# Tensor-engine filler matmuls, earlier second-half bias offsets, and reordered Pool work around the W1 remainders

A Trainium2 kernel in raw Bass, reviewed for correctness before it was run.

## The reference

~~~python
import numpy as np
import jax
import jax.numpy as jnp
def _softmax(x, axis=-1):
    return jax.nn.softmax(x, axis=axis)
def _gelu(x):
    return jax.nn.gelu(x, approximate=True)
def _silu(x):
    return jax.nn.silu(x)
def _sigmoid(x):
    return jax.nn.sigmoid(x)
def _layernorm(x, axis=-1, eps=1e-05):
    m = jnp.mean(x, axis=axis, keepdims=True)
    v = jnp.var(x, axis=axis, keepdims=True)
    return (x - m) / jnp.sqrt(v + eps)
def _scatter_add(tgt, idx, src, axis=0):
    return tgt.at[idx].add(src)
def _segment_sum(src, seg, n):
    return jax.ops.segment_sum(src, seg, n)
kernel_name = 'mk_metaformer_d1_conv_nchw256_r4_3e5cf8'
def setup_inputs(seed: int=0):
    np.random.seed(seed)
    _w = jnp.asarray
    def _rec_inputs():
        import jax
        import jax.numpy as jnp
        _gk = jax.random.key(seed)
        x = -0.0002928 + 1 * jax.random.normal(jax.random.fold_in(_gk, 1), (4, 64, 16, 16), jnp.float32)
        return x
    x = _rec_inputs()
    def _L0_conv_setup():
        import jax, jax.numpy as jnp
        import numpy as np
        B, C, H, W = (4, 64, 16, 16)
        D = 16
        key = jax.random.key(seed)
        ks = jax.random.split(key, 7)
        s_in = 1.0 / np.sqrt(C)
        return {'x': jax.random.normal(ks[0], (B, C, H, W), dtype=jnp.float32), 'wq': jax.random.uniform(ks[1], (D, C), jnp.float32, -s_in, s_in), 'bq': jax.random.uniform(ks[2], (D,), jnp.float32, -s_in, s_in), 'wk': jax.random.uniform(ks[3], (D, C), jnp.float32, -s_in, s_in), 'bk': jax.random.uniform(ks[4], (D,), jnp.float32, -s_in, s_in), 'wv': jax.random.uniform(ks[5], (C, C), jnp.float32, -s_in, s_in), 'bv': jax.random.uniform(ks[6], (C,), jnp.float32, -s_in, s_in)}
    _L0_conv_all = _L0_conv_setup()
    _L0_conv_in = {k: v for k, v in _L0_conv_all.items() if k in ('wq', 'bq', 'wk', 'bk', 'wv', 'bv')}
    del _L0_conv_all
    def _L0_ffn_setup():
        import jax, jax.numpy as jnp
        import numpy as np
        TOP_K = 2
        LN_EPS = 1e-05
        key = jax.random.key(seed)
        ks = jax.random.split(key, 8)
        B, S, D, E, H = (16, 256, 64, 8, 256)
        x = jax.random.normal(ks[0], (B, S, D), dtype=jnp.float32)
        Wr = jax.random.normal(ks[1], (D, E), dtype=jnp.float32) * 0.1
        br = jnp.zeros((E,), dtype=jnp.float32)
        ln_g = jnp.ones((E, D), dtype=jnp.float32)
        ln_b = jnp.zeros((E, D), dtype=jnp.float32)
        W1 = jax.random.normal(ks[2], (E, D, H), dtype=jnp.float32) * (1.0 / np.sqrt(D))
        b1 = jnp.zeros((E, H), dtype=jnp.float32)
        W2 = jax.random.normal(ks[3], (E, H, D), dtype=jnp.float32) * (1.0 / np.sqrt(H))
        b2 = jnp.zeros((E, D), dtype=jnp.float32)
        return {'x': x, 'Wr': Wr, 'br': br, 'ln_g': ln_g, 'ln_b': ln_b, 'W1': W1, 'b1': b1, 'W2': W2, 'b2': b2}
    _L0_ffn_all = _L0_ffn_setup()
    _L0_ffn_in = {k: v for k, v in _L0_ffn_all.items() if k in ('Wr', 'br', 'ln_g', 'ln_b', 'W1', 'b1', 'W2', 'b2')}
    del _L0_ffn_all
    return {'x': x, 'L0_conv_wq': _L0_conv_in['wq'], 'L0_conv_bq': _L0_conv_in['bq'], 'L0_conv_wk': _L0_conv_in['wk'], 'L0_conv_bk': _L0_conv_in['bk'], 'L0_conv_wv': _L0_conv_in['wv'], 'L0_conv_bv': _L0_conv_in['bv'], 'L0_ffn_Wr': _L0_ffn_in['Wr'], 'L0_ffn_br': _L0_ffn_in['br'], 'L0_ffn_ln_g': _L0_ffn_in['ln_g'], 'L0_ffn_ln_b': _L0_ffn_in['ln_b'], 'L0_ffn_W1': _L0_ffn_in['W1'], 'L0_ffn_b1': _L0_ffn_in['b1'], 'L0_ffn_W2': _L0_ffn_in['W2'], 'L0_ffn_b2': _L0_ffn_in['b2']}
def reference(x, L0_conv_wq, L0_conv_bq, L0_conv_wk, L0_conv_bk, L0_conv_wv, L0_conv_bv, L0_ffn_Wr, L0_ffn_br, L0_ffn_ln_g, L0_ffn_ln_b, L0_ffn_W1, L0_ffn_b1, L0_ffn_W2, L0_ffn_b2):
    import jax
    import jax.numpy as jnp
    def _L0_conv_ref(x, wq, bq, wk, bk, wv, bv):
        import jax, jax.numpy as jnp
        import numpy as np
        B, C, H, W = (4, 64, 16, 16)
        D = 16
        b, c, h, w = x.shape
        xf = x.reshape(b, c, h * w)
        q = jnp.einsum('dc,bcn->bnd', wq, xf) + bq
        k = jnp.einsum('dc,bcn->bdn', wk, xf) + bk[:, None]
        v = jnp.einsum('oc,bcn->bon', wv, xf) + bv[:, None]
        attn = jax.nn.softmax(jnp.einsum('bnd,bdm->bnm', q, k), axis=-1)
        out = jnp.einsum('bcm,bnm->bcn', v, attn)
        return out.reshape(b, c, h, w)
    def _L0_ffn_ref(x, Wr, br, ln_g, ln_b, W1, b1, W2, b2):
        import jax, jax.numpy as jnp
        import numpy as np
        TOP_K = 2
        LN_EPS = 1e-05
        B, S, D = x.shape
        N = B * S
        xt = x.reshape(N, D)
        logits = xt @ Wr + br
        probs = jax.nn.softmax(logits, axis=-1)
        top_p, top_idx = jax.lax.top_k(probs, TOP_K)
        weights = top_p / top_p.sum(axis=-1, keepdims=True)
        mu = xt.mean(axis=-1, keepdims=True)
        var = ((xt - mu) ** 2).mean(axis=-1, keepdims=True)
        xn = (xt - mu) * jax.lax.rsqrt(var + LN_EPS)
        xe = xn[None, :, :] * ln_g[:, None, :] + ln_b[:, None, :]
        h = jax.nn.gelu(jnp.einsum('end,edh->enh', xe, W1) + b1[:, None, :], approximate=False)
        y = jnp.einsum('enh,ehd->end', h, W2) + b2[:, None, :]
        y_tok = jnp.transpose(y, (1, 0, 2))
        sel = jnp.take_along_axis(y_tok, top_idx[:, :, None], axis=1)
        out = (weights[:, :, None] * sel).sum(axis=1)
        return out.reshape(B, S, D)
    def _gn(v, G=32, eps=1e-05):
        B_, C_, H_, W_ = v.shape
        g = v.reshape(B_, G, C_ // G, H_, W_)
        m = jnp.mean(g, axis=(2, 3, 4), keepdims=True)
        s = jnp.var(g, axis=(2, 3, 4), keepdims=True)
        return ((g - m) / jnp.sqrt(s + eps)).reshape(v.shape)
    def _ln_c(v, eps=1e-06):
        m = jnp.mean(v, axis=1, keepdims=True)
        s = jnp.var(v, axis=1, keepdims=True)
        return (v - m) / jnp.sqrt(s + eps)
    def _ln_t(v, eps=1e-05):
        m = jnp.mean(v, axis=-1, keepdims=True)
        s = jnp.var(v, axis=-1, keepdims=True)
        return (v - m) / jnp.sqrt(s + eps)
    def _to_tokens(v):
        B_, C_, H_, W_ = v.shape
        return v.reshape(B_, C_, H_ * W_).transpose(0, 2, 1)
    def _from_tokens(t, like):
        B_, C_, H_, W_ = like.shape
        return t.transpose(0, 2, 1).reshape(B_, C_, H_, W_)
    x = x + _L0_conv_ref(_ln_c(x), L0_conv_wq, L0_conv_bq, L0_conv_wk, L0_conv_bk, L0_conv_wv, L0_conv_bv)
    t = _to_tokens(x)
    t = t + _L0_ffn_ref(_ln_t(t), L0_ffn_Wr, L0_ffn_br, L0_ffn_ln_g, L0_ffn_ln_b, L0_ffn_W1, L0_ffn_b1, L0_ffn_W2, L0_ffn_b2)
    x = _from_tokens(t, x)
    return x
_drawn_inputs = setup_inputs
def setup_inputs(seed=0):
    import zlib
    import numpy as np
    out = dict(_drawn_inputs(seed))
    spreads = {'L0_ffn_br': (0.0, 0.1),
     'L0_ffn_ln_g': (1.0, 0.2),
     'L0_ffn_ln_b': (0.0, 0.1),
     'L0_ffn_b1': (0.0, 0.1),
     'L0_ffn_b2': (0.0, 0.1)}
    factors = {}
    for name, (base, spread) in spreads.items():
        noise = np.random.default_rng([zlib.crc32(name.encode()), seed]).standard_normal(out[name].shape)
        drawn = base * np.exp(spread * noise) if base else spread * noise
        out[name] = jnp.asarray(drawn.astype(out[name].dtype))
    for name, factor in factors.items():
        out[name] = (out[name] * factor).astype(out[name].dtype)
    return out
~~~

## The kernel before

This version passed the check below.

~~~python
from contextlib import ExitStack
import concourse.bass as bass
from concourse import mybir
F32 = mybir.dt.float32
F16 = mybir.dt.float16
U32 = mybir.dt.uint32
ALU = mybir.AluOpType
ACT = mybir.ActivationFunctionType
AX_X = mybir.AxisListType.X
P = 128
IMAGES, C, PIX = 4, 64, 256
D = 16
E, HID = 8, 256
HALVES = 2
IMG = IMAGES // HALVES
TOK = IMG * PIX
TILES = TOK // P
PT = PIX // P
J = HID // P
UNITS = E * J
CA = C + 1
DB = 32
QK = 3 * DB
EPS_C, EPS_T = 1e-6, 1e-5
F1_AT, LOGITS_AT = 2, (2, 4)
ROUTE_AT = (2, 7)
TANH_AT = (6, 11)
SXA = 2.0 ** 4
SWA = 2.0 ** 4
SS = (SXA * SWA) ** 2
SX = 2.0 ** 8
SW = 2.0 ** 8
SG = 2.0 ** -8
WARM = 12
RING = 8
ZB, YB = 4, 4
GB = 4
A_WQ, A_WK, A_WV, A_WR, A_BV, A_BQ, A_BK, A_END = 0, QK, 2 * QK, 2 * QK + C, 2 * QK + C + E, \
    2 * QK + 2 * C + E, 2 * QK + 2 * C + E + 1, 2 * QK + 2 * C + E + 2
F_G, F_B, F_B1, F_BR, F_END = 0, E, 2 * E, 2 * E + UNITS, 3 * E + UNITS
LAG = 6
SUB_END, SUM_END = 29, 14
GLAG = 1
def cast_on_act(g):
    return g % 8 in (0, 3, 6)
def sub_on_pool(g):
    return g % 8 in (1, 4, 7) and g < SUB_END
def sum_on_pool(s):
    return s < SUM_END
def gated_before(g):
    return max(0, (g - LAG - GLAG) // J)
def count(which, g):
    return sum(1 for i in range(g + 1) if which(i))
def build_block(nc, x, attn_w, ffn_w, w1, w2, b2, out):
    with ExitStack() as ctx:
        def sb(name, shape, dt=F32):
            return ctx.enter_context(nc.sbuf_tensor(name, shape, dt))
        def sem(name):
            return ctx.enter_context(nc.semaphore(name))
        banks = ctx.enter_context(nc.psum_tensor("banks", [P, 8, 512], F32))
        BK = [[banks[:, 4 * h + i, :] for i in range(4)] for h in range(HALVES)]
        ps_xn = [BK[h][1] for h in range(HALVES)]
        ps_q = [BK[h][2] for h in range(HALVES)]
        ps_k = [BK[h][3] for h in range(HALVES)]
        ps_V = [BK[h][0][:, 0:TILES * C].rearrange("p (t c) -> p t c", t=TILES) for h in range(HALVES)]
        ps_S = [[BK[h][1 + i].rearrange("p (t m) -> p t m", t=PT) for i in range(IMG)] for h in range(HALVES)]
        ps_PT = [[BK[h][(3, 0)[i]] for i in range(IMG)] for h in range(HALVES)]
        ps_O = [BK[h][1].rearrange("p (t c) -> p t c", t=TILES) for h in range(HALVES)]
        ps_b1 = [BK[1][1 - i][:, 0:UNITS // 2] for i in range(2)]
        ps_F = [BK[h][2] for h in range(HALVES)]
        ps_L = [BK[h][3][:, 0:TILES * E].rearrange("p (t e) -> p t e", t=TILES) for h in range(HALVES)]
        ps_z = [BK[h][i] for h in range(HALVES) for i in (1, 2)]
        ps_y = [BK[h][i][:, 0:TILES * C].rearrange("p (t c) -> p t c", t=TILES)
                for h in range(HALVES) for i in (0, 3)]
        X = sb("X", [P, IMAGES * PT, C])
        PA = sb("PA", [P, A_END])
        PF = sb("PF", [P, F_END])
        WA = sb("WA", [P, A_BV], F16)
        gS = sb("gS", [P, E])
        b1S = sb("b1S", [P, UNITS])
        B2F = sb("B2F", [C, E, C])
        B2S = sb("B2S", [C, E, C], F16)
        ones = sb("ones", [C, P], F16)
        BA = sb("BA", [QK, 2])
        warm = sb("warm", [1, 1])
        W1F = sb("W1F", [P, E, J, P])
        W1G = sb("W1G", [P, E, J, P])
        W1S = sb("W1S", [P, E, J, P], F16)
        W2F = sb("W2F", [P, UNITS, C])
        W2G = sb("W2G", [P, UNITS, C])
        W2S = sb("W2S", [P, 2, UNITS, C], F16)
        ident = sb("ident", [P, P])
        iota = sb("iota", [P, E])
        half = sb("half", [P, TILES])
        zeros = sb("zeros", [P, TOK], F16)
        def both(name, shape, dt=F32):
            return [sb(f"{name}{h}", shape, dt) for h in range(HALVES)]
        st = both("st", [P, TILES, 6])
        mv = both("mv", [P, TILES, 2])
        base1 = both("base1", [P, TILES])
        rs1 = both("rs1", [P, TILES])
        XC = both("XC", [P, TILES, C])
        X1 = both("X1", [P, TILES, 2, C])
        X1H = both("X1H", [P, TOK], F16)
        X1L = both("X1L", [P, TOK], F16)
        QS = both("QS", [QK, TOK], F16)
        KS = both("KS", [QK, TOK], F16)
        XV = both("XV", [P, TILES, C])
        VH = both("VH", [P, TILES, CA], F16)
        VL = both("VL", [P, TILES, CA], F16)
        peak = both("peak", [P, TILES])
        nmax = both("nmax", [P, TILES])
        PR = both("PR", [P, TILES, PIX])
        PTH = both("PTH", [P, IMG, PT, PIX], F16)
        PTL = both("PTL", [P, IMG, PT, PIX], F16)
        rsum = both("rsum", [P, TILES])
        T = both("T", [P, TILES, C])
        st2 = both("st2", [P, TILES, 6])
        mv2 = both("mv2", [P, TILES, 2])
        base2 = both("base2", [P, 2, TILES])
        rs2 = both("rs2", [P, 2, TILES])
        TC = both("TC", [P, TILES, C])
        X2 = both("X2", [P, TILES, 2, C])
        XH = both("XH", [P, TOK], F16)
        XL = both("XL", [P, TOK], F16)
        inv2 = both("inv2", [P, TILES])
        ratio = both("ratio", [P, TILES])
        LG = both("LG", [P, TILES, E])
        top = both("top", [P, TILES, 8])
        topi = both("topi", [P, TILES, 8], U32)
        topf = both("topf", [P, TILES, 2])
        gap = both("gap", [P, TILES])
        th = both("th", [P, TILES])
        wab = both("wab", [P, 2, TILES])
        hot = both("hot", [P, 2, TILES, E])
        gate = both("gate", [P, TILES, E])
        part = both("part", [P, 2, TILES, E])
        acc = both("acc", [P, TILES, C])
        gated = sb("gated", [P, GB, TILES, C])
        H32 = sb("H32", [P, RING, TOK])
        HH = sb("HH", [P, RING, TOK], F16)
        HL = sb("HL", [P, RING, TOK], F16)
        x_in = [sem(f"x_in{h}") for h in range(HALVES)]
        attn_in = sem("attn_in")
        ffn_in = sem("ffn_in")
        w1_in = [sem(f"w1_in{i}") for i in range(2)]
        w2_in = sem("w2_in")
        out_done = [sem(f"out_done{h}") for h in range(HALVES)]
        pool_step = sem("pool_step")
        ident_ready = sem("ident_ready")
        half_ready = sem("half_ready")
        zeros_ready = sem("zeros_ready")
        ones_ready = sem("ones_ready")
        iota_ready = sem("iota_ready")
        vec_step = sem("vec_step")
        WA_hi = sem("WA_hi")
        WA_ready = sem("WA_ready")
        gS_ready = sem("gS_ready")
        b1_ps = sem("b1_ps")
        b1_ready = sem("b1_ready")
        b2_in = sem("b2_in")
        b2_hi = sem("b2_hi")
        b2_ready = sem("b2_ready")
        BA_ready = sem("BA_ready")
        W1_scaled = sem("W1_scaled")
        W1_hi = sem("W1_hi")
        W1_ready = sem("W1_ready")
        W2_scaled = sem("W2_scaled")
        W2_hi = sem("W2_hi")
        W2_ready = sem("W2_ready")
        var1_ready = sem("var1_ready")
        rs1_ready = sem("rs1_ready")
        xc_ready = sem("xc_ready")
        t_ready = sem("t_ready")
        tc_ready = sem("tc_ready")
        x1_ready = sem("x1_ready")
        xn_ps = sem("xn_ps")
        X1H_ready = sem("X1H_ready")
        X1L_ready = sem("X1L_ready")
        q_ps = sem("q_ps")
        k_ps = sem("k_ps")
        V_ps = sem("V_ps")
        q_hi = sem("q_hi")
        k_hi = sem("k_hi")
        q_ready = sem("q_ready")
        k_ready = sem("k_ready")
        V_hi = sem("V_hi")
        V_ready = sem("V_ready")
        S_ps = sem("S_ps")
        peak_ready = sem("peak_ready")
        xv_ready = sem("xv_ready")
        nmax_ready = sem("nmax_ready")
        prob_ready = sem("prob_ready")
        PT_ps = sem("PT_ps")
        PT_hi = sem("PT_hi")
        PT_ready = sem("PT_ready")
        O_ps = sem("O_ps")
        var2_ready = sem("var2_ready")
        rs2_ready = sem("rs2_ready")
        rs2b_ready = sem("rs2b_ready")
        x2_ready = sem("x2_ready")
        F_ps = sem("F_ps")
        XH_ready = sem("XH_ready")
        XL_ready = sem("XL_ready")
        L_ps = sem("L_ps")
        gap_ready = sem("gap_ready")
        th_ready = sem("th_ready")
        gate_ready = sem("gate_ready")
        logits_ready = sem("logits_ready")
        top_ready = sem("top_ready")
        topf_ready = sem("topf_ready")
        wab_ready = sem("wab_ready")
        z_ready = sem("z_ready")
        h32_ready = sem("h32_ready")
        hh_act = sem("hh_act")
        hh_dve = sem("hh_dve")
        hl_pool = sem("hl_pool")
        hl_dve = sem("hl_dve")
        layer2_done = sem("layer2_done")
        y_used = sem("y_used")
        summed = sem("summed")
        block = ctx.enter_context(nc.Block())
        def wait_hh(eng, g):
            if cast_on_act(g):
                eng.wait_ge(hh_act, count(cast_on_act, g))
            else:
                eng.wait_ge(hh_dve, g + 1 - count(cast_on_act, g))
        def wait_hl(eng, g):
            if sub_on_pool(g):
                eng.wait_ge(hl_pool, count(sub_on_pool, g))
            else:
                eng.wait_ge(hl_dve, g + 1 - count(sub_on_pool, g))
        @block.sync
        def _(sp):
            sp.dma_start(X[:, 0:TILES, :], x[:, 0:TILES, :]).then_inc(x_in[0], 16)
            sp.dma_start(X[:, TILES:2 * TILES, :], x[:, TILES:2 * TILES, :]).then_inc(x_in[1], 16)
            sp.dma_start(PA[:, :], attn_w).then_inc(attn_in, 16)
            sp.dma_start(PF[:, :], ffn_w).then_inc(ffn_in, 16)
            sp.dma_start(W1F[:, 0:2, :, :], w1[:, 0:2, :, :]).then_inc(w1_in[0], 16)
            sp.dma_start(W2F[:, :, :], w2).then_inc(w2_in, 16)
            sp.dma_start(W1F[:, 2:E, :, :], w1[:, 2:E, :, :]).then_inc(w1_in[1], 16)
            sp.dma_start(B2F[:, :, :], b2).then_inc(b2_in, 16)
            for h in range(HALVES):
                sp.wait_ge(summed, E * (h + 1))
                sp.dma_start(out[:, TILES * h:TILES * h + TILES, :], acc[h][:, :, :]).then_inc(out_done[h], 16)
            for h in range(HALVES):
                sp.wait_ge(out_done[h], 16)
        @block.gpsimd
        def _(pool):
            nc.gpsimd.memset(zeros[:, :], 0.0).then_inc(zeros_ready, 1)
            nc.gpsimd.memset(half[:, :], -0.5).then_inc(half_ready, 1)
            nc.gpsimd.memset(ident[:, :], 0.0).then_inc(pool_step, 1)
            pool.wait_ge(pool_step, 1)
            nc.gpsimd.affine_select(out=ident[:, :], in_=ident[:, :], compare_op=ALU.not_equal, fill=1.0,
                                    base=0, pattern=[[-1, P]], channel_multiplier=1)\
                .then_inc(ident_ready, 1)
            for h in range(HALVES):
                nc.gpsimd.memset(VH[h][:, :, C:CA], SXA * SWA)
                nc.gpsimd.memset(VL[h][:, :, C:CA], 0.0)
            nc.gpsimd.memset(ones[:, :], 1.0).then_inc(ones_ready, 1)
            for h in range(HALVES):
                pool.wait_ge(var1_ready, h + 1)
                pool.wait_ge(half_ready, 1)
                nc.gpsimd.tensor_tensor(rs1[h][:, :], base1[h][:, :], half[:, :], ALU.pow)\
                    .then_inc(rs1_ready, 1)
            for e in range(E):
                last = nc.gpsimd.memset(iota[:, e:e + 1], float(e))
            last.then_inc(iota_ready, 1)
            def scale_w1(q):
                pool.wait_ge(w1_in[min(q, 1)], 16)
                pool.wait_ge(gS_ready, 1)
                es = slice(2 * q, 2 * q + 2)
                nc.gpsimd.tensor_tensor(W1G[:, es, :, :].rearrange("p e j m -> p e (j m)"),
                                        W1F[:, es, :, :].rearrange("p e j m -> p e (j m)"),
                                        gS[:, es].unsqueeze(2).broadcast_to([P, 2, HID]),
                                        ALU.mult).then_inc(W1_scaled, 1)
            def rest_w1(q):
                pool.wait_ge(W1_hi, q + 1)
                pool.wait_ge(W1_scaled, min(q + 2, 4))
                es = slice(2 * q, 2 * q + 2)
                nc.gpsimd.tensor_tensor(W1S[C:P, es, :, :], W1G[C:P, es, :, :], W1S[C:P, es, :, :],
                                        ALU.subtract).then_inc(W1_ready, 1)
            def negate_peaks(h, i):
                pool.wait_ge(peak_ready, IMG * h + i + 1)
                im = slice(PT * i, PT * i + PT)
                nc.gpsimd.tensor_scalar(nmax[h][:, im], peak[h][:, im], -1.0 / SS, None, ALU.mult)\
                    .then_inc(nmax_ready, 1)
            scale_w1(0)
            scale_w1(1)
            rest_w1(0)
            pool.wait_ge(W1_ready, 1)
            negate_peaks(0, 0)
            negate_peaks(0, 1)
            scale_w1(2)
            rest_w1(1)
            pool.wait_ge(W1_ready, 2)
            negate_peaks(1, 0)
            negate_peaks(1, 1)
            for h in range(HALVES):
                nc.gpsimd.tensor_tensor(XV[h][:, :, :], X[:, TILES * h:TILES * h + TILES, :],
                                        PA[:, A_BV:A_BV + C].unsqueeze(1).broadcast_to([P, TILES, C]),
                                        ALU.add).then_inc(xv_ready, 1)
            scale_w1(3)
            def second_pow(h, k, done):
                pool.wait_ge(var2_ready, h + 1)
                nc.gpsimd.tensor_tensor(rs2[h][:, k, :], base2[h][:, k, :], half[:, :], ALU.pow)\
                    .then_inc(done, 1)
            second_pow(0, 0, rs2_ready)
            pool.wait_ge(W2_hi, 1)
            nc.gpsimd.tensor_tensor(W2S[:, 1, :, :], W2G[:, :, :], W2S[:, 0, :, :], ALU.subtract)\
                .then_inc(W2_ready, 1)
            second_pow(1, 0, rs2_ready)
            second_pow(0, 1, rs2b_ready)
            second_pow(1, 1, rs2b_ready)
            pool.wait_ge(rs2b_ready, HALVES)
            rest_w1(2)
            rest_w1(3)
            pool.wait_ge(W1_ready, 4)
            def sum_y(s):
                if sum_on_pool(s):
                    h = s // E
                    pool.wait_ge(y_used, s + 1)
                    if s % E > 0:
                        pool.wait_ge(summed, s)
                    before = T[h] if s % E == 0 else acc[h]
                    nc.gpsimd.tensor_tensor(acc[h][:, :, :], before[:, :, :], gated[:, s % GB, :, :], ALU.add)\
                        .then_inc(summed, 1)
            for g in range(HALVES * UNITS):
                if sub_on_pool(g):
                    r = g % RING
                    pool.wait_ge(h32_ready, g + 1)
                    wait_hh(pool, g)
                    if g >= RING:
                        pool.wait_ge(layer2_done, g - RING + 1)
                    nc.gpsimd.tensor_tensor(HL[:, r, :], H32[:, r, :], HH[:, r, :], ALU.subtract)\
                        .then_inc(hl_pool, 1)
                for s in range(gated_before(g), gated_before(g + 1)):
                    sum_y(s)
            for s in range(gated_before(HALVES * UNITS), HALVES * E):
                sum_y(s)
        @block.scalar
        def _(act):
            act.wait_ge(attn_in, 16)
            nc.scalar.mul(WA[:, :], PA[:, 0:A_BV], SWA).then_inc(WA_hi, 1)
            for h in range(HALVES):
                act.wait_ge(xn_ps, h + 1)
                nc.scalar.copy(X1H[h][:, :], ps_xn[h]).then_inc(X1H_ready, 1)
            def split_w1(q):
                act.wait_ge(W1_scaled, q + 1)
                nc.scalar.copy(W1S[:, 2 * q:2 * q + 2, :, :], W1G[:, 2 * q:2 * q + 2, :, :]).then_inc(W1_hi, 1)
            act.wait_ge(b2_in, 16)
            nc.scalar.mul(B2S[:, :, :], B2F[:, :, :], SW).then_inc(b2_hi, 1)
            act.wait_ge(BA_ready, 1)
            for h in range(HALVES):
                act.wait_ge(q_ps, h + 1)
                nc.scalar.activation(QS[h][:, :], ps_q[h][0:QK, :], ACT.Identity, bias=BA[:, 0:1])\
                    .then_inc(q_hi, 1)
                act.wait_ge(k_ps, h + 1)
                nc.scalar.activation(KS[h][:, :], ps_k[h][0:QK, :], ACT.Identity, bias=BA[:, 1:2])\
                    .then_inc(k_hi, 1)
            def exps(h, i):
                act.wait_ge(nmax_ready, IMG * h + i + 1)
                for t in range(PT):
                    k = PT * i + t
                    last = nc.scalar.activation(PR[h][:, k, :], ps_S[h][i][:, t, :], ACT.Exp,
                                                bias=nmax[h][:, k:k + 1], scale=1.0 / SS)
                last.then_inc(prob_ready, 1)
            def round_probs(h, i):
                act.wait_ge(PT_ps, IMG * h + i + 1)
                nc.scalar.copy(PTH[h][:, i, :, :], ps_PT[h][i].rearrange("p (t n) -> p t n", t=PT))\
                    .then_inc(PT_hi, 1)
            def round_values(h):
                act.wait_ge(V_ps, h + 1)
                nc.scalar.copy(VH[h][:, :, 0:C], ps_V[h]).then_inc(V_hi, 1)
            round_values(0)
            split_w1(0)
            act.wait_ge(w2_in, 16)
            nc.scalar.mul(W2G[:, :, :], W2F[:, :, :], SW).then_inc(W2_scaled, 1)
            exps(0, 0)
            exps(0, 1)
            round_values(1)
            split_w1(1)
            exps(1, 0)
            round_probs(0, 0)
            exps(1, 1)
            round_probs(0, 1)
            round_probs(1, 0)
            round_probs(1, 1)
            act.wait_ge(W2_scaled, 1)
            nc.scalar.copy(W2S[:, 0, :, :], W2G[:, :, :]).then_inc(W2_hi, 1)
            nc.scalar.activation(warm[:, :], half[0:1, 0:1], ACT.Gelu)
            split_w1(2)
            split_w1(3)
            def round_x(h):
                act.wait_ge(F_ps, h + 1)
                nc.scalar.copy(XH[h][:, :], ps_F[h]).then_inc(XH_ready, 1)
            round_x(0)
            for g in range(HALVES * UNITS):
                u, r = g % UNITS, g % RING
                if g == 1:
                    round_x(1)
                for h in range(HALVES):
                    if g == TANH_AT[h]:
                        act.wait_ge(gap_ready, h + 1)
                        nc.scalar.activation(th[h][:, :], gap[h][:, :], ACT.Tanh, scale=0.5)\
                            .then_inc(th_ready, 1)
                if g in (0, UNITS // 2):
                    act.wait_ge(b1_ready, g // (UNITS // 2) + 1)
                act.wait_ge(z_ready, g + 1)
                if g >= RING:
                    wait_hl(act, g - RING)
                    act.wait_ge(layer2_done, g - RING + 1)
                if cast_on_act(g):
                    nc.scalar.activation(HH[:, r, :], ps_z[g % ZB], ACT.Gelu, bias=b1S[:, u:u + 1],
                                         scale=1.0 / (SX * SW)).then_inc(hh_act, 1)
                nc.scalar.activation(H32[:, r, :], ps_z[g % ZB], ACT.Gelu, bias=b1S[:, u:u + 1],
                                     scale=1.0 / (SX * SW)).then_inc(h32_ready, 1)
        @block.vector
        def _(dve):
            chain = [0]
            def step(ins):
                chain[0] += 1
                ins.then_inc(vec_step, 1)
                dve.wait_ge(vec_step, chain[0])
            def stats(src, s6, m2):
                for t in range(TILES):
                    last = nc.vector.bn_stats(s6[:, t, :], src[:, t, :])
                step(last)
                for t in range(TILES):
                    last = nc.vector.bn_aggr(m2[:, t, :], s6[:, t, :])
                step(last)
            def center(out, src, m2):
                return nc.vector.tensor_tensor(out[:, :, :], src, m2[:, :, 0:1].broadcast_to([P, TILES, C]),
                                        ALU.subtract)
            def scale_twice(out, src, rs):
                return nc.vector.tensor_tensor(out[:, :, :, :],
                                               src[:, :, :].unsqueeze(2).broadcast_to([P, TILES, 2, C]),
                                               rs.unsqueeze(2).unsqueeze(3).broadcast_to([P, TILES, 2, C]),
                                               ALU.mult)
            for h in range(HALVES):
                dve.wait_ge(x_in[h], 16)
                stats(X[:, TILES * h:TILES * h + TILES, :], st[h], mv[h])
                nc.vector.tensor_scalar(base1[h][:, :], mv[h][:, :, 1], EPS_C, SXA ** -2, ALU.add, ALU.mult)\
                    .then_inc(var1_ready, 1)
            for h in range(HALVES):
                center(XC[h], X[:, TILES * h:TILES * h + TILES, :], mv[h]).then_inc(xc_ready, 1)
                dve.wait_ge(xc_ready, h + 1)
                dve.wait_ge(rs1_ready, h + 1)
                scale_twice(X1[h], XC[h], rs1[h][:, :]).then_inc(x1_ready, 1)
            dve.wait_ge(WA_hi, 1)
            nc.vector.scalar_tensor_tensor(out=WA[C:P, :], in0=PA[C:P, 0:A_BV], scalar=SWA, in1=WA[C:P, :],
                                           op0=ALU.mult, op1=ALU.subtract).then_inc(WA_ready, 1)
            nc.vector.tensor_scalar(BA[:, :], PA[0:QK, A_BQ:A_BQ + 2], SXA * SWA, None, ALU.mult)\
                .then_inc(BA_ready, 1)
            dve.wait_ge(ffn_in, 16)
            nc.vector.tensor_scalar(gS[:, :], PF[:, F_G:F_G + E], SW, None, ALU.mult).then_inc(gS_ready, 1)
            for h in range(HALVES):
                dve.wait_ge(X1H_ready, h + 1)
                nc.vector.tensor_tensor(X1L[h][:, :], ps_xn[h], X1H[h][:, :], ALU.subtract).then_inc(X1L_ready, 1)
            dve.wait_ge(b2_hi, 1)
            nc.vector.scalar_tensor_tensor(out=B2S[DB:C, :, :], in0=B2F[DB:C, :, :], scalar=SW,
                                           in1=B2S[DB:C, :, :], op0=ALU.mult, op1=ALU.subtract)\
                .then_inc(b2_ready, 1)
            dve.wait_ge(BA_ready, 1)
            def rest_qk(h):
                dve.wait_ge(q_hi, h + 1)
                nc.vector.scalar_tensor_tensor(out=QS[h][DB:2 * DB, :], in0=ps_q[h][DB:2 * DB, :],
                                               scalar=BA[DB:2 * DB, 0:1], in1=QS[h][DB:2 * DB, :],
                                               op0=ALU.add, op1=ALU.subtract).then_inc(q_ready, 1)
                dve.wait_ge(k_hi, h + 1)
                nc.vector.scalar_tensor_tensor(out=KS[h][2 * DB:QK, :], in0=ps_k[h][2 * DB:QK, :],
                                               scalar=BA[2 * DB:QK, 1:2], in1=KS[h][2 * DB:QK, :],
                                               op0=ALU.add, op1=ALU.subtract).then_inc(k_ready, 1)
            def take_offsets(i):
                dve.wait_ge(b1_ps, i + 1)
                us = slice(UNITS // 2 * i, UNITS // 2 * (i + 1))
                nc.vector.tensor_tensor(b1S[:, us], ps_b1[i], PF[:, F_B1 + us.start:F_B1 + us.stop],
                                        ALU.add).then_inc(b1_ready, 1)
            def peaks(h, i):
                dve.wait_ge(S_ps, IMG * h + i + 1)
                nc.vector.tensor_reduce(peak[h][:, PT * i:PT * i + PT], ps_S[h][i], AX_X, ALU.max)\
                    .then_inc(peak_ready, 1)
            def rest_values(h):
                dve.wait_ge(V_hi, h + 1)
                nc.vector.tensor_tensor(VL[h][:, :, 0:C], ps_V[h], VH[h][:, :, 0:C], ALU.subtract)\
                    .then_inc(V_ready, 1)
            def rest_probs(h, i):
                dve.wait_ge(PT_hi, IMG * h + i + 1)
                nc.vector.tensor_tensor(PTL[h][:, i, :, :], ps_PT[h][i].rearrange("p (t n) -> p t n", t=PT),
                                        PTH[h][:, i, :, :], ALU.subtract).then_inc(PT_ready, 1)
            def sum_tokens(h):
                dve.wait_ge(O_ps, h + 1)
                dve.wait_ge(xv_ready, h + 1)
                step(nc.vector.reciprocal(rsum[h][:, :], ps_O[h][:, :, C]))
                for t in range(TILES):
                    last = nc.vector.scalar_tensor_tensor(out=T[h][:, t, :], in0=ps_O[h][:, t, 0:C],
                                                          scalar=rsum[h][:, t:t + 1], in1=XV[h][:, t, :],
                                                          op0=ALU.mult, op1=ALU.add)
                last.then_inc(t_ready, 1)
            def second_stats(h):
                dve.wait_ge(t_ready, h + 1)
                stats(T[h], st2[h], mv2[h])
                nc.vector.tensor_scalar(base2[h][:, 0, :], mv2[h][:, :, 1], (1.0 + EPS_T) / SX ** 2,
                                        (EPS_T / SX) ** 2, ALU.mult, ALU.add)
                nc.vector.tensor_scalar(base2[h][:, 1, :], mv2[h][:, :, 1], EPS_T, None, ALU.add)\
                    .then_inc(var2_ready, 1)
                center(TC[h], T[h][:, :, :], mv2[h]).then_inc(tc_ready, 1)
            def second_norm(h):
                dve.wait_ge(tc_ready, h + 1)
                dve.wait_ge(rs2_ready, h + 1)
                scale_twice(X2[h], TC[h], rs2[h][:, 0, :]).then_inc(x2_ready, 1)
            def rest_x(h):
                dve.wait_ge(XH_ready, h + 1)
                nc.vector.tensor_tensor(XL[h][:, :], ps_F[h], XH[h][:, :], ALU.subtract).then_inc(XL_ready, 1)
            rest_qk(0)
            rest_qk(1)
            peaks(0, 0)
            peaks(0, 1)
            take_offsets(0)
            rest_values(0)
            peaks(1, 0)
            peaks(1, 1)
            rest_values(1)
            rest_probs(0, 0)
            rest_probs(0, 1)
            rest_probs(1, 0)
            rest_probs(1, 1)
            sum_tokens(0)
            second_stats(0)
            sum_tokens(1)
            second_norm(0)
            second_stats(1)
            rest_x(0)
            second_norm(1)
            def route(h, stage):
                if stage == 0:
                    dve.wait_ge(rs2b_ready, h + 1)
                    step(nc.vector.reciprocal(inv2[h][:, :], rs2[h][:, 0, :]))
                    step(nc.vector.scalar_tensor_tensor(out=ratio[h][:, :], in0=rs2[h][:, 1, :],
                                                        scalar=1.0 / SWA, in1=inv2[h][:, :],
                                                        op0=ALU.mult, op1=ALU.mult))
                    dve.wait_ge(L_ps, h + 1)
                    for t in range(TILES):
                        last = nc.vector.scalar_tensor_tensor(out=LG[h][:, t, :], in0=ps_L[h][:, t, :],
                                                              scalar=ratio[h][:, t:t + 1],
                                                              in1=PF[:, F_BR:F_BR + E],
                                                              op0=ALU.mult, op1=ALU.add)
                    last.then_inc(logits_ready, 1)
                elif stage == 1:
                    dve.wait_ge(logits_ready, h + 1)
                    for t in range(TILES):
                        last = nc.vector.max(top[h][:, t, :], LG[h][:, t, :])
                    last.then_inc(top_ready, 1)
                elif stage == 2:
                    dve.wait_ge(top_ready, h + 1)
                    nc.vector.tensor_tensor(gap[h][:, :], top[h][:, :, 0], top[h][:, :, 1], ALU.subtract)\
                        .then_inc(gap_ready, 1)
                    for t in range(TILES):
                        last = nc.vector.max_index(topi[h][:, t, :], top[h][:, t, :], LG[h][:, t, :])
                    step(last)
                    nc.vector.tensor_copy(topf[h][:, :, :], topi[h][:, :, 0:2]).then_inc(topf_ready, 1)
                elif stage == 3:
                    dve.wait_ge(iota_ready, 1)
                    dve.wait_ge(topf_ready, h + 1)
                    for k in range(2):
                        nc.vector.tensor_tensor(hot[h][:, k, :, :],
                                                iota[:, :].unsqueeze(1).broadcast_to([P, TILES, E]),
                                                topf[h][:, :, k:k + 1].broadcast_to([P, TILES, E]),
                                                ALU.is_equal)
                    dve.wait_ge(th_ready, h + 1)
                    for k in range(2):
                        last = nc.vector.tensor_scalar(wab[h][:, k, :], th[h][:, :], (0.5 - k) * SG, 0.5 * SG,
                                                       ALU.mult, ALU.add)
                    last.then_inc(wab_ready, 1)
                elif stage == 4:
                    dve.wait_ge(wab_ready, h + 1)
                    for k in range(2):
                        last = nc.vector.tensor_tensor(part[h][:, k, :, :], hot[h][:, k, :, :],
                                                       wab[h][:, k, :].unsqueeze(2)
                                                       .broadcast_to([P, TILES, E]), ALU.mult)
                    step(last)
                    nc.vector.tensor_tensor(gate[h][:, :, :], part[h][:, 0, :, :], part[h][:, 1, :, :],
                                            ALU.add).then_inc(gate_ready, 1)
            def gate_y(s):
                h, e = s // E, s % E
                dve.wait_ge(layer2_done, J * (s + 1))
                if e == 0:
                    dve.wait_ge(gate_ready, h + 1)
                if s >= GB:
                    dve.wait_ge(summed, s - GB + 1)
                nc.vector.tensor_tensor(gated[:, s % GB, :, :], ps_y[s % YB],
                                        gate[h][:, :, e:e + 1].broadcast_to([P, TILES, C]), ALU.mult)\
                    .then_inc(y_used, 1)
                if not sum_on_pool(s):
                    dve.wait_ge(y_used, s + 1)
                    dve.wait_ge(summed, s)
                    nc.vector.tensor_tensor(acc[h][:, :, :], acc[h][:, :, :], gated[:, s % GB, :, :], ALU.add)\
                        .then_inc(summed, 1)
            for g in range(HALVES * UNITS):
                r = g % RING
                if g == 1:
                    rest_x(1)
                if g == 3:
                    take_offsets(1)
                for h in range(HALVES):
                    if 0 <= g - ROUTE_AT[h] < 5:
                        route(h, g - ROUTE_AT[h])
                for s in range(gated_before(g), gated_before(g + 1)):
                    gate_y(s)
                if not (cast_on_act(g) and sub_on_pool(g)):
                    dve.wait_ge(h32_ready, g + 1)
                if not cast_on_act(g):
                    nc.vector.tensor_copy(HH[:, r, :], H32[:, r, :]).then_inc(hh_dve, 1)
                if not sub_on_pool(g):
                    wait_hh(dve, g)
                    if g >= RING:
                        dve.wait_ge(layer2_done, g - RING + 1)
                    nc.vector.tensor_tensor(HL[:, r, :], H32[:, r, :], HH[:, r, :], ALU.subtract)\
                        .then_inc(hl_dve, 1)
            for s in range(gated_before(HALVES * UNITS), HALVES * E):
                gate_y(s)
        @block.tensor
        def _(pe):
            pe.wait_ge(zeros_ready, 1)
            for n in range(WARM):
                nc.tensor.matmul(BK[0][0], zeros[:, 0:P], zeros[:, :], start=True, stop=True)
            pe.wait_ge(ident_ready, 1)
            for h in range(HALVES):
                pe.wait_ge(x1_ready, h + 1)
                for t in range(TILES):
                    last = nc.tensor.transpose(ps_xn[h][:, P * t:P * t + P],
                                               X1[h][:, t, :, :].rearrange("p k c -> p (k c)"), ident[:, :])
                last.then_inc(xn_ps, 1)
            def two_parts(dst, weights, part_h, part_l):
                for n, part in enumerate((part_h, part_l)):
                    last = nc.tensor.matmul(dst, part, weights, start=(n == 0), stop=(n == 1))
                return last
            pe.wait_ge(WA_ready, 1)
            for h in range(HALVES):
                for n, (part, ready) in enumerate(((X1H, X1H_ready), (X1L, X1L_ready))):
                    pe.wait_ge(ready, h + 1)
                    for ps, w, done in ((ps_q, A_WQ, q_ps), (ps_k, A_WK, k_ps)):
                        last = nc.tensor.matmul(ps[h][0:QK, :], WA[:, w:w + QK], part[h][:, :],
                                                start=(n == 0), stop=(n == 1))
                        if n == 1:
                            last.then_inc(done, 1)
                for t in range(TILES):
                    ts = slice(P * t, P * t + P)
                    last = two_parts(ps_V[h][:, t, :], WA[:, A_WV:A_WV + C], X1H[h][:, ts], X1L[h][:, ts])
                last.then_inc(V_ps, 1)
            pe.wait_ge(ffn_in, 16)
            def offsets(u):
                i, c = divmod(u, UNITS // 2)
                pe.wait_ge(w1_in[0 if u < 2 * J else 1], 16)
                last = nc.tensor.matmul(ps_b1[i][:, c:c + 1], W1F[:, u // J, u % J, :],
                                        PF[:, F_B + u // J:F_B + u // J + 1], start=True, stop=True)
                if c == UNITS // 2 - 1:
                    last.then_inc(b1_ps, 1)
            def scores(h, i):
                pe.wait_ge(q_ready, h + 1)
                pe.wait_ge(k_ready, h + 1)
                for t in range(PT):
                    k = PT * i + t
                    last = nc.tensor.matmul(ps_S[h][i][:, t, :], QS[h][:, P * k:P * k + P],
                                            KS[h][:, PIX * i:PIX * i + PIX], start=True, stop=True)
                last.then_inc(S_ps, 1)
            def turn_probs(h, i):
                pe.wait_ge(prob_ready, IMG * h + i + 1)
                if i == 1:
                    pe.wait_ge(V_ready, h + 1)
                for t in range(PT):
                    for m in range(PT):
                        c = PIX * m + P * t
                        last = nc.tensor.transpose(ps_PT[h][i][:, c:c + P], PR[h][:, PT * i + t, P * m:P * m + P],
                                                   ident[:, :])
                last.then_inc(PT_ps, 1)
            def attend(h, i):
                pe.wait_ge(V_ready, h + 1)
                pe.wait_ge(PT_ready, IMG * h + i + 1)
                for t in range(PT):
                    k = PT * i + t
                    for m in range(PT):
                        ph = PTH[h][:, i, m, P * t:P * t + P]
                        pl = PTL[h][:, i, m, P * t:P * t + P]
                        vh, vl = VH[h][:, PT * i + m, :], VL[h][:, PT * i + m, :]
                        nc.tensor.matmul(ps_O[h][:, k, 0:CA], ph, vh, start=(m == 0), stop=False)
                        nc.tensor.matmul(ps_O[h][:, k, 0:CA], ph, vl, start=False, stop=False)
                        last = nc.tensor.matmul(ps_O[h][:, k, 0:CA], pl, vh, start=False, stop=(m == PT - 1))
                if i == IMG - 1:
                    last.then_inc(O_ps, 1)
            pe.wait_ge(X1L_ready, HALVES)
            for u in range(0, 3):
                offsets(u)
            scores(0, 0)
            scores(0, 1)
            for u in range(3, 8):
                offsets(u)
            pe.wait_ge(b1_ready, 1)
            scores(1, 0)
            scores(1, 1)
            turn_probs(0, 0)
            turn_probs(0, 1)
            turn_probs(1, 0)
            pe.wait_ge(ones_ready, 1)
            turn_probs(1, 1)
            attend(0, 0)
            attend(0, 1)
            attend(1, 0)
            attend(1, 1)
            for u in range(8, 12):
                offsets(u)
            def turn_x(h):
                pe.wait_ge(x2_ready, h + 1)
                for t in range(TILES):
                    last = nc.tensor.transpose(ps_F[h][:, P * t:P * t + P],
                                               X2[h][:, t, :, :].rearrange("p k c -> p (k c)"), ident[:, :])
                last.then_inc(F_ps, 1)
            turn_x(0)
            def logits(h):
                pe.wait_ge(XL_ready, h + 1)
                for t in range(TILES):
                    ts = slice(P * t, P * t + P)
                    last = two_parts(ps_L[h][:, t, :], WA[:, A_WR:A_WR + E], XH[h][:, ts], XL[h][:, ts])
                last.then_inc(L_ps, 1)
            def layer1(g):
                h, e, j = g // UNITS, (g % UNITS) // J, g % J
                pe.wait_ge(W1_ready, e // 2 + 1)
                if g in (0, 3):
                    pe.wait_ge(XL_ready, g // 3 + 1)
                if g == 2:
                    pe.wait_ge(t_ready, HALVES)
                if g >= ZB:
                    pe.wait_ge(h32_ready, g - ZB + 1)
                nc.tensor.matmul(ps_z[g % ZB], W1S[:, e, j, :], XH[h][:, :], start=True, stop=False)
                nc.tensor.matmul(ps_z[g % ZB], W1S[:, e, j, :], XL[h][:, :], start=False, stop=True)\
                    .then_inc(z_ready, 1)
            def layer2(g):
                u, j, s = g % UNITS, g % J, g // J
                if j == 0 and s >= YB:
                    pe.wait_ge(y_used, s - YB + 1)
                if j == 0 and s < YB and s % 2 == 1:
                    pe.wait_ge(logits_ready, s // 2 + 1)
                if j == 0:
                    nc.tensor.matmul(ps_y[s % YB], ones[:, :],
                                     B2S[:, u // J, :].unsqueeze(1).broadcast_to([C, TILES, C]),
                                     start=True, stop=False, skip_group_check=True)
                wait_hh(pe, g)
                wait_hl(pe, g)
                for t in range(TILES):
                    hh = HH[:, g % RING, P * t:P * t + P]
                    hl = HL[:, g % RING, P * t:P * t + P]
                    nc.tensor.matmul(ps_y[s % YB][:, t, :], hh, W2S[:, 0, u, :],
                                     start=False, stop=False, skip_group_check=True)
                    nc.tensor.matmul(ps_y[s % YB][:, t, :], hh, W2S[:, 1, u, :],
                                     start=False, stop=False, skip_group_check=True)
                    last = nc.tensor.matmul(ps_y[s % YB][:, t, :], hl, W2S[:, 0, u, :],
                                            start=False, stop=(j == J - 1), skip_group_check=True)
                last.then_inc(layer2_done, 1)
            for g in range(HALVES * UNITS + LAG):
                if g == F1_AT:
                    turn_x(1)
                if g < HALVES * UNITS:
                    layer1(g)
                if g == 1:
                    for u in range(12, 16):
                        offsets(u)
                for h in range(HALVES):
                    if g == LOGITS_AT[h]:
                        logits(h)
                if g == LAG:
                    pe.wait_ge(W2_ready, 1)
                    pe.wait_ge(b2_ready, 1)
                if g >= LAG:
                    layer2(g - LAG)
_OUTS = [((P, IMAGES * PT, C), 'float32')]
def laid_out(x, L0_conv_wq, L0_conv_bq, L0_conv_wk, L0_conv_bk, L0_conv_wv, L0_conv_bv, L0_ffn_Wr,
             L0_ffn_br, L0_ffn_ln_g, L0_ffn_ln_b, L0_ffn_W1, L0_ffn_b1, L0_ffn_W2, L0_ffn_b2):
    import numpy as np
    tokens = x.reshape(IMAGES, C, PT, P).transpose(3, 0, 2, 1).reshape(P, IMAGES * PT, C)
    a = np.zeros((P, A_END), np.float32)
    f = np.zeros((P, F_END), np.float32)
    for top in (0, C):
        rows = slice(top, top + C)
        for b in range(3):
            a[rows, A_WQ + DB * b:A_WQ + DB * b + D] = L0_conv_wq.T
            a[rows, A_WK + DB * b:A_WK + DB * b + D] = L0_conv_wk.T
        a[rows, A_WV:A_WV + C] = L0_conv_wv.T
        a[rows, A_WR:A_WR + E] = L0_ffn_Wr
        f[rows, F_G:F_G + E] = L0_ffn_ln_g.T
    f[0:C, F_B:F_B + E] = L0_ffn_ln_b.T
    for b in range(3):
        a[DB * b:DB * b + D, A_BQ] = L0_conv_bq
        a[DB * b:DB * b + D, A_BK] = L0_conv_bk
    a[:, A_BV:A_BV + C] = L0_conv_bv
    f[:, F_B1:F_B1 + UNITS] = L0_ffn_b1.reshape(UNITS, P).T
    f[:, F_BR:F_BR + E] = L0_ffn_br
    b2 = np.zeros((C, E, C), np.float32)
    b2[0] = b2[DB] = L0_ffn_b2
    w1 = L0_ffn_W1.transpose(1, 0, 2).reshape(1, C, E, J, P)
    w1 = np.concatenate([w1, w1]).reshape(P, E, J, P)
    w2 = L0_ffn_W2.reshape(UNITS, P, C).transpose(1, 0, 2)
    return {"x": tokens, "attn_w": a, "ffn_w": f, "w1": w1, "w2": w2, "b2": b2}
def kernel(**inputs):
    import numpy as _np
    import concourse.bacc as _bacc
    from concourse import mybir as _mybir
    from concourse.bass_utils import run_bass_kernel_spmd as _run
    nc = _bacc.Bacc("TRN2", target_bir_lowering=False, num_devices=1)
    arrays, args = {}, []
    for name, a in laid_out(**{k: _np.asarray(v) for k, v in inputs.items()}).items():
        a = _np.ascontiguousarray(a)
        arrays[f"in_{name}_dram"] = a
        args.append(nc.dram_tensor(f"in_{name}_dram", a.shape, _mybir.dt.from_np(a.dtype), kind="ExternalInput").ap())
    for i, (shape, dtype) in enumerate(_OUTS):
        dt = _mybir.dt.from_np(_np.dtype(dtype))
        args.append(nc.dram_tensor(f"out_{i}_dram", shape, dt, kind="ExternalOutput").ap())
    build_block(nc, *args)
    r = _run(nc, [arrays], core_ids=[0])
    got = tuple(r.results[0][f"out_{i}_dram"] for i in range(len(_OUTS)))
    return got[0].reshape(P, IMAGES, PT, C).transpose(1, 3, 2, 0).reshape(IMAGES, C, 16, 16)
~~~

## The change

The change tunes the schedule between attention and the expert loop. The Tensor engine runs four zero matmuls after the last `attend` and then all of the remaining `offsets`, so it stays busy while the Vector engine works and the loop starts with less to do. Pool negates the second half's score peaks before it forms the second W1 remainder, so the exponentials can start sooner, and `rest_w1` now takes the semaphore it drains on as an argument. The Vector engine takes the second half of the b1 offsets at trip `TAKE_AT` of its loop, which moves that add out of a crowded trip.

~~~diff
--- before.py
+++ after.py
@@ -30,8 +30,10 @@
 SS = (SXA * SWA) ** 2
 SX = 2.0 ** 8
 SW = 2.0 ** 8
 SG = 2.0 ** -8
+W2N, W3N, W4N = 4, 0, 0
+U1, U2_AT, TAKE_AT = 16, 4, 5
 WARM = 12
 RING = 8
 ZB, YB = 4, 4
 GB = 4
@@ -273,11 +275,11 @@
                 nc.gpsimd.tensor_tensor(W1G[:, es, :, :].rearrange("p e j m -> p e (j m)"),
                                         W1F[:, es, :, :].rearrange("p e j m -> p e (j m)"),
                                         gS[:, es].unsqueeze(2).broadcast_to([P, 2, HID]),
                                         ALU.mult).then_inc(W1_scaled, 1)
-            def rest_w1(q):
+            def rest_w1(q, before, done):
                 pool.wait_ge(W1_hi, q + 1)
-                pool.wait_ge(W1_scaled, min(q + 2, 4))
+                pool.wait_ge(before, done)
                 es = slice(2 * q, 2 * q + 2)
                 nc.gpsimd.tensor_tensor(W1S[C:P, es, :, :], W1G[C:P, es, :, :], W1S[C:P, es, :, :],
                                         ALU.subtract).then_inc(W1_ready, 1)
             def negate_peaks(h, i):
@@ -286,17 +288,17 @@
                 nc.gpsimd.tensor_scalar(nmax[h][:, im], peak[h][:, im], -1.0 / SS, None, ALU.mult)\
                     .then_inc(nmax_ready, 1)
             scale_w1(0)
             scale_w1(1)
-            rest_w1(0)
+            rest_w1(0, W1_scaled, 2)
             pool.wait_ge(W1_ready, 1)
             negate_peaks(0, 0)
             negate_peaks(0, 1)
             scale_w1(2)
-            rest_w1(1)
-            pool.wait_ge(W1_ready, 2)
             negate_peaks(1, 0)
             negate_peaks(1, 1)
+            rest_w1(1, nmax_ready, 4)
+            pool.wait_ge(W1_ready, 2)
             for h in range(HALVES):
                 nc.gpsimd.tensor_tensor(XV[h][:, :, :], X[:, TILES * h:TILES * h + TILES, :],
                                         PA[:, A_BV:A_BV + C].unsqueeze(1).broadcast_to([P, TILES, C]),
                                         ALU.add).then_inc(xv_ready, 1)
@@ -311,11 +313,10 @@
                 .then_inc(W2_ready, 1)
             second_pow(1, 0, rs2_ready)
             second_pow(0, 1, rs2b_ready)
             second_pow(1, 1, rs2b_ready)
-            pool.wait_ge(rs2b_ready, HALVES)
-            rest_w1(2)
-            rest_w1(3)
+            rest_w1(2, rs2b_ready, HALVES)
+            rest_w1(3, rs2b_ready, HALVES)
             pool.wait_ge(W1_ready, 4)
             def sum_y(s):
                 if sum_on_pool(s):
                     h = s // E
@@ -599,9 +600,9 @@
             for g in range(HALVES * UNITS):
                 r = g % RING
                 if g == 1:
                     rest_x(1)
-                if g == 3:
+                if g == TAKE_AT:
                     take_offsets(1)
                 for h in range(HALVES):
                     if 0 <= g - ROUTE_AT[h] < 5:
                         route(h, g - ROUTE_AT[h])
@@ -620,11 +621,13 @@
             for s in range(gated_before(HALVES * UNITS), HALVES * E):
                 gate_y(s)
         @block.tensor
         def _(pe):
+            def keep_warm(bank):
+                nc.tensor.matmul(bank, zeros[:, 0:P], zeros[:, :], start=True, stop=True)
             pe.wait_ge(zeros_ready, 1)
             for n in range(WARM):
-                nc.tensor.matmul(BK[0][0], zeros[:, 0:P], zeros[:, :], start=True, stop=True)
+                keep_warm(BK[0][0])
             pe.wait_ge(ident_ready, 1)
             for h in range(HALVES):
                 pe.wait_ge(x1_ready, h + 1)
                 for t in range(TILES):
@@ -706,17 +709,23 @@
             attend(0, 0)
             attend(0, 1)
             attend(1, 0)
             attend(1, 1)
-            for u in range(8, 12):
+            for n in range(W2N):
+                keep_warm(ps_PT[1][1])
+            for u in range(8, U1):
                 offsets(u)
             def turn_x(h):
                 pe.wait_ge(x2_ready, h + 1)
                 for t in range(TILES):
                     last = nc.tensor.transpose(ps_F[h][:, P * t:P * t + P],
                                                X2[h][:, t, :, :].rearrange("p k c -> p (k c)"), ident[:, :])
                 last.then_inc(F_ps, 1)
+            for n in range(W3N):
+                keep_warm(ps_PT[1][0])
             turn_x(0)
+            for n in range(W4N):
+                keep_warm(ps_PT[1][0])
             def logits(h):
                 pe.wait_ge(XL_ready, h + 1)
                 for t in range(TILES):
                     ts = slice(P * t, P * t + P)
@@ -760,10 +769,10 @@
                 if g == F1_AT:
                     turn_x(1)
                 if g < HALVES * UNITS:
                     layer1(g)
-                if g == 1:
-                    for u in range(12, 16):
+                if g == U2_AT:
+                    for u in range(U1, 16):
                         offsets(u)
                 for h in range(HALVES):
                     if g == LOGITS_AT[h]:
                         logits(h)
~~~

## The check

The check is the build for the chip, then a run in the instruction-level simulator with its race detector on. The run must end, and the outputs must be finite and agree with the reference within bounds. The ways it can end:

A. it passes
B. a data race: two accesses to the same memory (SBUF, PSUM or DRAM) that nothing orders, a PSUM bank conflict among them
C. a semaphore race: a wait that different increments can meet, or an increment or clear that is not ordered with a wait and can change what the wait sees
D. deadlock or hang: instructions wait on each other for ever, whether the build finds the cycle, the simulator stops, or the run times out
E. NaN or inf turns up in an output or on the way
F. wrong values: finite, but they differ from the reference by more than the check allows
G. a read of memory that was never written or still holds another tile's data, or an access out of bounds
H. the build refuses the kernel: no space, an operand or instruction that the hardware rules do not allow, or a check of the builder such as low-precision accumulation
I. the chip stops the program with an error

## The review, before the run

**Bank of the second offsets (least trust).** `ps_b1[1]` is `BK[1][0][:, 0:8]`. The same bank holds `ps_PT[1][1]` earlier and `ps_y[2]` later.

- Writer: `offsets(8..15)` on PE, now all before `turn_x(0)`.
- Reader: DVE `take_offsets(1)`, ordered after the writes by `dve.wait_ge(b1_ps, i + 1)`.
- Next writer: the b2 matmul of `layer2(4)` (s = 2, j = 0), issued at PE loop trip 10 with `start=True` over columns 0:256.

What makes that write wait for the DVE read? In `layer2(4)`, `s >= YB` is false and `s % 2 == 1` is false. The b2 matmul also comes before `wait_hh` and `wait_hl`. So only PE's earlier waits can help:

- `layer2(3)`: `hl_dve >= 3`, which is HL for g = 0, 2, 3, so DVE is through trip 3.
- `layer2(2)`: `hh_dve >= 2`, `hl_dve >= 2` and `logits_ready >= 1`, which reach DVE trip 2.
- `layer2(1)`: `hh_dve >= 1` and `hl_pool >= 1`, which reach DVE trip 1.
- `layer1(10)`: `h32_ready >= 7`, so ACT is through trip 6. ACT trip 6 waits for `gap_ready >= 1`, which comes from route stage 2 at DVE trip 4. ACT waits for `b1_ready >= 2` only at trip 8.
- `W1_ready >= 3` reaches Pool's `rest_w1(2)`, which knows only pre-loop DVE work.

With the old `g == 3`, the read preceded HL(3) in DVE program order, so `hl_dve >= 3` covered it. With `TAKE_AT = 5` the read comes after everything PE has observed. The first PE wait that would cover it is `wait_hl(pe, 5)` at trip 11, one trip late. PE's write and DVE's read of the same eight columns are therefore unordered.

In likely timing DVE reads first, so values may well come out right. A detector that works on ordering should still report it. The Trainium skill's PSUM page also says that a TensorE write and a VectorE access to one bank and quadrant at the same time raise a collision error.

**Filler matmuls.** `keep_warm(ps_PT[1][1])` overwrites BK[1][0]. `attend(1, 1)` has already waited for `PT_ready >= 4`. That is DVE's `rest_probs(1, 1)`, which itself waited for ACT's `PT_hi >= 4`. Safe. `zeros` is [P, 512] fp16 and `zeros_ready` was waited for; the output is exactly one bank, start and stop both set. W3N and W4N are 0, so they emit nothing.

**Offsets.** U1 = 16 leaves `range(16, 16)` empty at U2_AT. `b1_ps` is incremented at u = 7 and u = 15, two in all. `w1_in[1]` was waited for, and each column is a closed group. Nothing else writes BK[1][0] between these writes and `layer2(4)`.

**b1_ready.** Two increments. ACT waits for 1 at g = 0 and 2 at g = 8. DVE reaches trip 5 without needing ACT trip 8, so there is no cycle.

**Pool order.** `negate_peaks(1, *)` needs `peak_ready` 3 and 4. Those need PE `scores(1, *)` and DVE work, none of which waits for `W1_ready >= 2`. `rest_w1(1, nmax_ready, 4)` waits for all four negations, which precede it in Pool order. ACT's `split_w1(1)` needs only `W1_scaled >= 2`. No deadlock.

**W1 remainders.** `W1_hi >= q + 1` implies `W1_scaled >= q + 1` through ACT, so dropping the explicit W1_scaled wait loses no dependency on W1G. The new drains name the Pool instruction just ahead: nmax 4 for q = 1, rs2b 2 for q = 2. For q = 3 the Pool instruction ahead covers the same partitions, C:P. `W1_ready` still totals four, in the order q = 0 to 3.

**Numerics, shapes, memory.** No arithmetic, dtype or allocation changes. The zero fillers leave nothing behind that is later accumulated: `offsets` and the b2 matmul start fresh, and `take_offsets` reads only columns 0:8, all of which `offsets` wrote.

Chances: A 0.13, B 0.80, C 0.01, D 0.01, E 0.01, F 0.02, G 0.01, H 0.01, I 0.00.

Forecast: B.

## The result

The version failed with a data race.

~~~text
PsumBankConflict: PSUM bank conflict (core 0): PE WRITE(banks) and the earlier DVE READ(banks) both use PSUM bank 4, partitions 0-31, and nothing orders them: the earlier instruction is DVE instruction #102 and engine PE is only synchronized with DVE instructions through #95. Two engines may not access one 2048-byte PSUM bank within the same 32-partition quadrant at the same time, reads included and whether or not their bytes overlap (here partitions 0-127 on DVE and 0-127 on PE): the bank is one single-ported RAM per partition and the hardware does not arbitrate. On trn2 the NEFF runs to completion and NRT reports TRAINIUM_NC_ERROR_TYPE_PSUM_COLLISION (NRT_EXEC_COMPLETED_WITH_ERR, code 1004), a colliding read can return corrupted data and a colliding Activation or DVE write is mostly dropped; measured for every pairing of a PE write, an Activation read or write and a DVE read or write in one block, clean across quadrants and across banks. Order the two with a semaphore wait, or put them on different banks. (neuron-cc's scheduler fences such pairs, in a pass concourse does not run; Tile serializes the accesses to each PSUM bank.)
Prior Instruction I-580 : DVE TensorTensor wait:S[b1_ps]>=2 out=[dt.float32@b1S_set+8:[[16, 128], [1, 8]]] in=[dt.float32@banks_set+2048:[[4096, 128], [1, 8]], dt.float32@PF_set+24:[[40, 128], [1, 8]]] op=AluOpType.add  update:S[b1_ready]++1
Current Instruction I-1097 :  PE Matmult out=[dt.float32@banks_set+2048:[[4096, 128], [1, 256]]] in=[dt.float16@B2S_set+128:[[512, 64], [0, 4], [1, 64]], dt.float16@ones_set:[[128, 64], [1, 128]]] start_tensor_calc=True stop_tensor_calc=False tile_size=(64, 128) tile_position=(0, 0) 
~~~

## The repair

A later version passed the same check. Against the failing version:

~~~diff
--- before.py
+++ after.py
@@ -31,7 +31,7 @@
 SX = 2.0 ** 8
 SW = 2.0 ** 8
 SG = 2.0 ** -8
-W2N, W3N, W4N = 4, 0, 0
+W2N, W3N, W4N = 0, 0, 0
 U1, U2_AT, TAKE_AT = 16, 4, 5
 WARM = 12
 RING = 8
@@ -747,6 +747,8 @@
                 u, j, s = g % UNITS, g % J, g // J
                 if j == 0 and s >= YB:
                     pe.wait_ge(y_used, s - YB + 1)
+                if j == 0 and s == 2:
+                    pe.wait_ge(b1_ready, 2)
                 if j == 0 and s < YB and s % 2 == 1:
                     pe.wait_ge(logits_ready, s // 2 + 1)
                 if j == 0:
~~~

## Which parts matter

Each of these was run through the same check:

- only the part of the repair at lines 34 to 34 (from `W2N, W3N, W4N = 4, 0, 0`) of the failing version: failed with a data race, as before
- only the part of the repair at lines 750 to 750 (from `if j == 0 and s < YB and s % 2 == 1:`) of the failing version: passed the check

## Why

**The fault.** The line that causes it is `U1, U2_AT, TAKE_AT = 16, 4, 5`, together with `if g == TAKE_AT:` on the Vector engine. They move `take_offsets(1)` from DVE trip 3 to DVE trip 5, while the next PE write to the bank stays where it was.

**The bank.** `ps_b1[1]` is `BK[1][0][:, 0:UNITS // 2]`, which starts at word 4 × 512 = 2048 of `banks`, so it is bank 4. `ps_y[2]` is the same bank. The message fits:

- The DVE instruction reads `banks_set+2048`, 8 columns, into `b1S_set+8`. That is `take_offsets(1)`.
- The PE instruction writes `banks_set+2048`, 256 columns, from `B2S_set+128`. Since 128 = 2 × 64, this is expert 2. It is the first matmul of `layer2(4)` (s = 2, j = 0), issued at PE trip 10 because `LAG` is 6. The later user with the same operands, s = 10, first waits for `y_used`.

**What PE knows of DVE when it issues that matmul.**

- `layer2(3)` waits for `hl_dve` at 3, which is HL(3) in DVE trip 3.
- `layer1(10)` waits for `h32_ready` at 7, which is ACT trip 6. `TANH_AT[0]` is 6, so ACT has waited there for `gap_ready`, and the gap subtraction is the first instruction of DVE trip 4.
- In `layer2(4)` the condition `s >= YB` is false, `s % 2 == 1` is false, and the matmul stands above `wait_hh(pe, g)`.

The numbers in the message agree. After the gap subtraction, DVE trip 4 issues four `max_index`, one `tensor_copy` to `topf` and one to HH(4). `take_offsets(1)` at the head of trip 5 is therefore the seventh instruction after it. If the gap is #95, the read is #102, exactly as reported.

With the read at trip 3 it stood before HL(3) in DVE order, so the `hl_dve` wait covered it. No wait was written for that read itself. The order came from where the call happened to stand.

**The repair.** These lines remove the fault:

`if j == 0 and s == 2:`
`pe.wait_ge(b1_ready, 2)`

`b1_ready` is raised by the reading instruction itself. Both increments come from DVE in program order, so a value of 2 means the second read has completed. This is a cure: PE cannot start the overwriting matmul before then. With this part alone the version passed, so the wait also makes no cycle. The read waits for `b1_ps` at 2, which PE raises before its loop.

`W2N, W3N, W4N = 0, 0, 0` has nothing to do with the failure. Alone, it left the data race as before, and the version with the wait passed with all four filler matmuls in place. The reordering on Pool, the `rest_w1` argument and the earlier `offsets` were left unchanged by the repair, so none of them needed undoing.

**Not settled.** Setting `TAKE_AT` back to 3 should also order the two through `hl_dve` (not run). The message shows missing order. It does not show that the two accesses overlapped in time, nor whether any output value was wrong.

## On a chip

It can do harm. The Trainium skill's PSUM page says that a TensorE write and a VectorE read of one bank and quadrant at the same time raise `PSUM_COLLISION`, end the run with status 1004 and mostly give the reader wrong data; by the code, a PE write that came first would put b2 sums into the hidden-layer offsets of units 8 to 15. Nothing shown tells whether the two would meet in time on a chip.

## The review in hindsight

The review named the fault, the bank, both instructions and the letter. The deciding step was to ask "What makes that write wait for the DVE read?" and then to list the PE waits before that write that reach furthest into DVE's loop, with their values. Following `h32_ready >= 7` through ACT trip 6 to `gap_ready` reached the same DVE point that the message prints as #95.

One detail is off. The review says "The first PE wait that would cover it is `wait_hl(pe, 5)` at trip 11". `wait_hh(pe, 5)` stands one line earlier, needs `hh_dve` at 4, and HH(5) also follows `take_offsets(1)` in DVE trip 5. So that wait already covers the read. It is still one trip too late, and the conclusion is unchanged.

It was also right to clear the filler matmuls and the Pool reordering: the run with only the added wait passed with both in place.

## What to carry to other kernels

When a read of a PSUM bank is moved later in one engine's program, find the next writer of that bank and list which of the writer's waits still reach the read in its new place. An order that came only from a later instruction's semaphore in program order is lost when the read moves past that instruction. The Trainium skill's PSUM page advises guarding by bank and quadrant; here a wait on the semaphore raised by the read itself, placed directly before the overwriting matmul, was the whole cure.
